# A change to a kernel

A Trainium2 kernel in Tile for eight cores. Each change is traced through the code before it is run; then its result is given, and at the end why.

## The inputs

From the reference program:

~~~python
kernel_name = 'mk_audio_tower_d1_tok_audfeat1024_r4_31e672'
~~~

The reference program's inputs, by name, type and shape, before any split over the cores:

~~~text
x: bfloat16 [32, 375, 80]
L0_tok_W1: bfloat16 [640, 256]
L0_tok_b1: bfloat16 [256]
L0_tok_W2: bfloat16 [256, 256]
L0_tok_b2: bfloat16 [256]
L0_tok_gamma: bfloat16 [256]
L0_tok_beta: bfloat16 [256]
L0_attn_kernel: bfloat16 [3, 16, 256, 64]
L0_attn_WO: bfloat16 [1, 1024, 256]
L0_ffn_shared_up: bfloat16 [1, 256, 1024]
L0_ffn_shared_down: bfloat16 [1, 1024, 256]
L0_ffn_routed_up: bfloat16 [8, 256, 1024]
L0_ffn_routed_down: bfloat16 [8, 1024, 256]
L0_ffn_router_w: bfloat16 [256, 8]
~~~

## The kernel

This version passes the check below.

~~~python
from contextlib import ExitStack
import concourse.bass as bass
import concourse.tile as tile
from concourse import mybir
from concourse.replica_groups import get_cc_xor_peer_info
BF = mybir.dt.bfloat16
F32 = mybir.dt.float32
ACT = mybir.ActivationFunctionType
ALU = mybir.AluOpType
AX = mybir.AxisListType
B, S, H, D = 4, 93, 16, 64
T = B * S
SB, NO = 96, 5
NB = 8 + NO
NS = 8 * SB + 64 * NO
NCH = (NS + 127) // 128
OFFS = [b * SB if b < 8 else 8 * SB + (b - 8) * 64 for b in range(NB + 1)]
PARTS = [(0, 192), (192, 320), (512, 256), (768, NS - 768)]
LINES = [(0, 512), (512, NS - 512)]
SG_AT = {8: (0,), 9: (1, 2), 10: (3, 4), 11: (5, 6), 12: (7, 8)}
SY_AT = {4: (0,), 5: (1,), 6: (2,), 7: (3,), 8: (4,), 9: (5,), 11: (6,)}
COMBINE_AT = {9: (0,), 10: (1, 2), 11: (3, 4), 12: (5, 6)}
GATED_AT = {5: (0,), 6: (1, 2), 7: (3, 4), 8: (5,)}
ST_DVE = (1, 3, 5, 7)
COPY_AT = {5: (3,)}
F16 = mybir.dt.float16
I32 = mybir.dt.int32
TT = 124
EPS = 1e-5
GROUPS = [list(range(8))]
def input_shard_spec():
    return {"x": (("core_a", "core_b", "hbm"), None, None)}
LIMIT = 40.0
def sync_dep(tc, inst, on, kind=mybir.DependencyClass.Sync):
    tc.add_manual_dep(inst.ins, on.ins.name, mybir.DependencyInfo(kind, mybir.DependencyReason.DATA), reason="order")
def kernel(tc, ins, outs):
    nc = tc.nc
    out = outs[0]
    with (
        tc.sbuf_pool(name="w", bufs=1) as wp,
        tc.sbuf_pool(name="s", bufs=1) as sp,
    ):
        es = ExitStack()
        ep = es.enter_context(tc.sbuf_pool(name="e", bufs=1))
        x = ins["x"]
        xs = ep.tile([94, B, 320], BF, name="xs", tag="t_d", bufs=1)
        nc.vector.memset(xs[64:94, :, 240:320], 0.0)
        nc.sync.dma_start(out=xs[0:93, :, :], in_=x[:, 0:372, :].rearrange("b (j f) d -> j b (f d)", f=4))
        CH = [(0, 107), (107, 107), (214, 106)]
        w1 = ep.tile([107, 3, 2, 256], BF, name="w1")
        W1 = ins["L0_tok_W1"].rearrange("(h r) n -> r h n", h=2)
        vec = ep.tile([4, 256], BF, name="vec")
        w2 = ep.tile([128, 2, 256], BF, name="w2")
        for c, (o, n) in enumerate(CH):
            (nc.sync if c == 1 else nc.scalar).dma_start(out=w1[0:n, c, :, :], in_=W1[o:o + n])
        nc.sync.dma_start(out=xs[93:94, :, 0:240], in_=x[:, 372:375, :].rearrange("b f d -> b (f d)").unsqueeze(0))
        for i, nm in enumerate(["L0_tok_b1", "L0_tok_b2", "L0_tok_gamma", "L0_tok_beta"]):
            (nc.scalar if i < 2 else nc.sync).dma_start(out=vec[i:i + 1, :], in_=ins[nm].rearrange("(a p) -> a p", a=1))
        nc.sync.dma_start(out=w2[:], in_=ins["L0_tok_W2"].rearrange("(k p) n -> p k n", p=128))
        nc.scalar.preload_act_table_set("natural_log_exp_and_others")
        wqk = ep.tile([128, 2, 2, 1024], BF, name="wqk")
        wqkv = ep.tile([128, 3, 16, 2, 64], BF, name="wqkv")
        wo = wp.tile([128, 8, 256], BF, name="wo")
        rw = wp.tile([128, 2, 8], BF, name="rw")
        up0 = wp.tile([128, 2, 1024], BF, name="up0")
        dn0 = wp.tile([128, 8, 256], BF, name="dn0")
        wr = wp.tile([128, 8, 4096], BF, name="wr")
        for i in range(3):
            nc.sync.dma_start(out=wqkv[:, i].rearrange("p h k d -> p h (k d)"),
                              in_=ins["L0_attn_kernel"][i].rearrange("h (p k) d -> p h (k d)", k=2))
        def late_loads(after):
            wov = ins["L0_attn_WO"][0].rearrange("(d p two) m -> two d p m", two=2, p=8)
            ds = [nc.sync.dma_start(out=wo[t * 64:(t + 1) * 64, :, :], in_=wov[t]) for t in range(2)]
            ds.append(nc.sync.dma_start(out=rw[:], in_=ins["L0_ffn_router_w"].rearrange("(k p) e -> p k e", p=128)))
            for e in range(9):
                us = ins["L0_ffn_shared_up"][0] if e == 0 else ins["L0_ffn_routed_up"][e - 1]
                dd = ins["L0_ffn_shared_down"][0] if e == 0 else ins["L0_ffn_routed_down"][e - 1]
                ds.append(nc.sync.dma_start(out=up0[:] if e == 0 else wr[:, e - 1, 0:2048].rearrange("p (k f) -> p k f", k=2),
                                            in_=us.rearrange("(k p) f -> p k f", p=128)))
                ds.append(nc.sync.dma_start(out=dn0[:] if e == 0 else wr[:, e - 1, 2048:4096].rearrange("p (k m) -> p k m", k=8),
                                            in_=dd.rearrange("(k p) m -> p k m", p=128)))
            for d in ds:
                sync_dep(tc, d, after)
        identf = wp.tile([128, 128], F32, name="identf")
        nc.gpsimd.memset(identf[:], 0.0)
        nc.gpsimd.affine_select(out=identf[:], in_=identf[:], compare_op=ALU.not_equal, fill=1.0, base=0,
                                pattern=[[-1, 128]], channel_multiplier=1)
        ident = wp.tile([128, 128], BF, name="ident")
        nc.vector.tensor_copy(ident[:], identf[:])
        ones = wp.tile([128, 128], BF, name="ones")
        nc.vector.memset(ones[:], 1.0)
        onesm = wp.tile([128, 128], BF, name="onesm")
        nc.vector.memset(onesm[:], 1.0 / 256)
        onesf = wp.tile([128, 1], F32, name="onesf")
        nc.vector.memset(onesf[:], 1.0)
        onesff = wp.tile([128, 128], F32, name="onesff")
        nc.vector.memset(onesff[:], 1.0)
        mhalf = wp.tile([128, 2], F32, name="mhalf")
        nc.vector.memset(mhalf[:], -0.5)
        epsc = wp.tile([128, 1], F32, name="epsc")
        nc.vector.memset(epsc[:], EPS)
        seli = wp.tile([32, 4], I32, name="seli")
        nc.gpsimd.iota(seli[:], [[-1, 4]], base=4, channel_multiplier=1)
        sel = wp.tile([32, 4], F32, name="sel")
        nc.vector.tensor_scalar(out=seli[:], in0=seli[:], scalar1=3, scalar2=None, op0=ALU.bitwise_and)
        nc.vector.tensor_scalar(out=sel[:], in0=seli[:], scalar1=0.0, scalar2=0.125, op0=ALU.is_equal, op1=ALU.mult)
        iotaS = wp.tile([128, NS], F16, name="iotaS")
        io8 = wp.tile([128, 8], F32, name="io8")
        io96 = wp.tile([128, 2, 8], F32, name="io96")
        io64 = wp.tile([128, 5], F32, name="io64")
        iob = wp.tile([1, NO], F32, name="iob")
        tri = wp.tile([128, 128], BF, name="tri")
        v = ep.tile([93, B, 16, 65], BF, name="v")
        def more_constants():
            nc.gpsimd.memset(v[:, :, :, 64:65], 1.0)
            nc.gpsimd.iota(iotaS[:], [[1, NS]], base=1, channel_multiplier=0, allow_small_or_imprecise_dtypes=True)
            nc.gpsimd.iota(io8[:], [[1, 8]], base=0, channel_multiplier=0, allow_small_or_imprecise_dtypes=True)
            for i in range(2):
                nc.gpsimd.iota(io96[:, i, :], [[SB, 8]], base=i, channel_multiplier=0, allow_small_or_imprecise_dtypes=True)
            nc.gpsimd.iota(io64[:], [[64, 5]], base=SB, channel_multiplier=0, allow_small_or_imprecise_dtypes=True)
            nc.gpsimd.iota(iob[:], [[1, NO]], base=0, channel_multiplier=0, allow_small_or_imprecise_dtypes=True)
            nc.gpsimd.memset(tri[:], 1.0)
            nc.gpsimd.affine_select(out=tri[:], in_=tri[:], compare_op=ALU.is_gt, fill=0.0, base=0,
                                    pattern=[[1, 128]], channel_multiplier=-1)
        more_constants()
        wsq = ep.tile([128, 2], F32, name="wsq")
        junk = ep.tile([128, 2048], BF, name="junk", tag="t_a", bufs=1)
        xT = ep.tile([107, 3, B, 94], BF, name="xT", tag="t_c", bufs=1)
        hhi = sp.tile([128, 2, T], BF, name="hhi")
        hlo = sp.tile([128, 2, T], BF, name="hlo")
        xn = sp.tile([128, 2, T], BF, name="xn")
        with tc.psum_pool(name="p1", bufs=1) as pp:
            pwm = pp.tile([128, 128], F32, name="pwm")
            def warm(n, after=None):
                for _ in range(n):
                    mm = nc.tensor.matmul(pwm[:], ones[:], ones[:], start=True, stop=True)
                    if after is not None:
                        sync_dep(tc, mm, after)
            warm(42)
            for c, (o, n) in enumerate(CH):
                pt = pp.tile([107, B, 94], BF, name="pt", bufs=2)
                for b in range(B):
                    nc.tensor.transpose(pt[0:n, b, :], xs[:, b, o:o + n], ident[0:94, 0:94])
                (nc.vector.tensor_copy if c != 1 else nc.scalar.copy)(xT[0:n, c, :, :], pt[0:n, :, :])
            pv = pp.tile([128, 4, 4], BF, name="pv", tag="sm")
            for m in range(2):
                nc.tensor.transpose(pv[:, m, :], vec[:, m * 128:(m + 1) * 128], ident[0:4, 0:4])
                nc.tensor.transpose(pv[:, 2 + m, :], vec[:, m:256:2], ident[0:4, 0:4])
            vecT = sp.tile([128, 4, 4], F32, name="vecT")
            nc.vector.tensor_copy(vecT[:], pv[:])
            h1f = ep.tile([128, 2, T], F32, name="h1f", tag="t_b", bufs=1)
            h1h = ep.tile([128, 2, T], BF, name="h1h", tag="t_e", bufs=1)
            h1l = ep.tile([128, 2, T], BF, name="h1l", tag="t_f", bufs=1)
            for m in range(2):
                ph = pp.tile([128, T], F32, name="ph", bufs=2)
                i = 0
                for c, (o, n) in enumerate(CH):
                    for hf in range(2):
                        nc.tensor.matmul(ph[:].rearrange("p (b s) -> p b s", b=B),
                                         w1[0:n, c, hf, m * 128:(m + 1) * 128],
                                         xT[0:n, c, :, hf:hf + 93], start=i == 0, stop=i == 5)
                        i += 1
                nc.scalar.activation(h1f[:, m, :], ph[:], ACT.Relu, bias=vecT[:, m, 0:1])
                nc.vector.tensor_copy(h1h[:, m, :], h1f[:, m, :])
                nc.vector.tensor_tensor(h1l[:, m, :], h1f[:, m, :], h1h[:, m, :], ALU.subtract)
            h2 = ep.tile([128, 2, T], F32, name="h2")
            st6 = ep.tile([128, 2, 6], F32, name="st6")
            mv = ep.tile([128, 2, 2], F32, name="mv")
            msm = ep.tile([128, 2], F32, name="msm")
            phs = [pp.tile([128, T], F32, name="ph", bufs=2) for m in range(2)]
            for m in range(2):
                ph = phs[m]
                i = 0
                for src in (h1h, h1l):
                    for k in range(2):
                        mm = nc.tensor.matmul(ph[:], w2[:, k, m:256:2], src[:, k, :], start=i == 0, stop=i == 3)
                        i += 1
                rl = nc.scalar.activation(h2[:, m, :], ph[:], ACT.Relu, bias=vecT[:, 2 + m, 1:2])
                nc.vector.bn_stats(st6[:, m, :], h2[:, m, :])
                nc.vector.bn_aggr(mv[:, m, :], st6[:, m, :])
            nc.vector.tensor_tensor(msm[:], mv[:, :, 0], mv[:, :, 0], ALU.mult)
            nc.vector.tensor_tensor(mv[:, :, 1], mv[:, :, 1], msm[:], ALU.add)
            ps4 = pp.tile([4, 128], F32, name="ps4", tag="sm")
            nc.tensor.transpose(ps4[:], mv[:].rearrange("p a b -> p (a b)"), identf[:])
            mine = ep.tile([4, 128], F32, name="mine")
            mi = nc.vector.tensor_copy(mine[:], ps4[:])
            every = ep.tile([32, 128], F32, name="every")
            with tc.collective(replica_groups=GROUPS, shared_outs=[every[:]], sems=1) as cc:
                (recv,) = cc.sems
                inc = cc.remote_dma_broadcast_einops(every[:], mine[:], remote_sem=recv, repeat="R p f -> S (R p) f")
                cc.wait_inc(recv, inc, acquire=[every[:]])
            for i in range(2):
                for k in range(2):
                    cpy = nc.vector.tensor_copy(wqk[:, i, k, :].rearrange("p (h d) -> p h d", d=64), wqkv[:, i, :, k, :])
                    sync_dep(tc, cpy, mi, mybir.DependencyClass.NoSync)
            for i in range(2):
                sq = nc.scalar.activation(junk[:], wqkv[:, i].rearrange("p h k d -> p (h k d)"), ACT.Square, accum_out=wsq[:, i:i + 1])
                sync_dep(tc, sq, rl, mybir.DependencyClass.NoSync)
            warm(14, after=mi)
            pg = pp.tile([128, 2, 2], F32, name="pg", tag="sm")
            nc.tensor.matmul(pg[:].rearrange("p a b -> p (a b)"), every[:], sel[:], start=True, stop=True)
            g = ep.tile([128, 2, 2], F32, name="g")
            gi = nc.vector.tensor_copy(g[:], pg[:])
            late_loads(gi)
            warm(38, after=gi)
            var = ep.tile([128, 2], F32, name="var")
            ab = ep.tile([128, 2, 2], F32, name="ab")
            nc.vector.tensor_tensor(var[:], g[:, :, 0], g[:, :, 0], ALU.mult)
            nc.vector.tensor_tensor(var[:], g[:, :, 1], var[:], ALU.subtract)
            nc.scalar.activation(var[:], var[:], ACT.Ln, bias=epsc[:])
            nc.scalar.activation(var[:], var[:], ACT.Exp, scale=-0.5)
            nc.vector.tensor_tensor(ab[:, 0, :], var[:], vecT[:, 2:4, 2], ALU.mult)
            nc.vector.tensor_tensor(ab[:, 1, :], g[:, :, 0], ab[:, 0, :], ALU.mult)
            nc.vector.tensor_tensor(ab[:, 1, :], vecT[:, 2:4, 3], ab[:, 1, :], ALU.subtract)
            hT = ep.tile([128, 2, T], F32, name="hT", tag="t_b", bufs=1)
            hsq = ep.tile([128, 2, T], BF, name="hsq", tag="t_c", bufs=1)
            for m in range(2):
                nc.vector.tensor_scalar(out=hhi[:, m, :], in0=h2[:, m, :], scalar1=ab[:, 0, m:m + 1], scalar2=ab[:, 1, m:m + 1],
                                        op0=ALU.mult, op1=ALU.add)
            nc.scalar.activation(hsq[:, 0, :], h2[:, 0, :], ACT.Square, scale=ab[:, 0, 0:1], bias=ab[:, 1, 0:1])
            nc.vector.tensor_tensor(hsq[:, 1, :], hhi[:, 1, :], hhi[:, 1, :], ALU.mult)
            for m in range(2):
                if m == 0:
                    nc.scalar.activation(hT[:, m, :], h2[:, m, :], ACT.Identity, scale=ab[:, 0, m:m + 1], bias=ab[:, 1, m:m + 1])
                else:
                    nc.vector.tensor_scalar(out=hT[:, m, :], in0=h2[:, m, :], scalar1=ab[:, 0, m:m + 1], scalar2=ab[:, 1, m:m + 1],
                                            op0=ALU.mult, op1=ALU.add)
                nc.gpsimd.tensor_tensor(hlo[:, m, :], hT[:, m, :], hhi[:, m, :], ALU.subtract)
            pm = pp.tile([128, T], F32, name="pm")
            pq = pp.tile([128, T], F32, name="pq")
            for k in range(2):
                nc.tensor.matmul(pm[:], onesm[:], hhi[:, k, :], start=k == 0, stop=k == 1)
            for k in range(2):
                hq = nc.tensor.matmul(pq[:], onesm[:], hsq[:, k, :], start=k == 0, stop=k == 1)
            warm(34, after=hq)
            msq = ep.tile([128, T], F32, name="msq", tag="t_d", bufs=1)
            rstd = ep.tile([128, T], F32, name="rstd", tag="t_e", bufs=1)
            rstdb = ep.tile([128, T], BF, name="rstdb")
            cen = ep.tile([128, 2, T], BF, name="cen", tag="t_f", bufs=1)
            HV = [slice(0, 186), slice(186, 372)]
            for hs in HV:
                nc.scalar.activation(msq[:, hs], pm[:, hs], ACT.Square)
                nc.vector.tensor_tensor(rstd[:, hs], pq[:, hs], msq[:, hs], ALU.subtract)
                nc.scalar.activation(rstd[:, hs], rstd[:, hs], ACT.Ln, bias=epsc[:])
                nc.scalar.activation(rstdb[:, hs], rstd[:, hs], ACT.Exp, scale=-0.5)
            for m in range(2):
                nc.vector.tensor_tensor(cen[:, m, :], hT[:, m, :], pm[:], ALU.subtract)
            for hs in HV:
                nc.vector.tensor_tensor(xn[:, :, hs], cen[:, :, hs], rstdb[:, hs].unsqueeze(1).broadcast_to([128, 2, 186]), ALU.mult)
        flag = sp.tile([1, 1], F32, name="flag")
        fl2 = sp.tile([1, 1], I32, name="fl2")
        acc = sp.tile([128, 3, 256], F32, name="acc")
        allo = [sp.tile([128, 7, 256], BF, name=f"allo{t}") for t in range(3)]
        ob = sp.tile([128, 3, 256], BF, name="ob")
        xfb = sp.tile([128, 3, 256], BF, name="xfb")
        gs = sp.tile([128, 8, T], BF, name="gs")
        xf = sp.tile([128, 3, 256], F32, name="xf")
        oh = sp.tile([124, 3, 2, 8], F32, name="oh")
        ohs = sp.tile([124, 3, 2, 8], F32, name="ohs")
        mk = sp.tile([124, 3, 8], BF, name="mk")
        base1 = sp.tile([124, 3, 8], F32, name="base1")
        s1 = sp.tile([124, 3, 8], F32, name="s1")
        sl0 = sp.tile([124, 3, 2], F32, name="sl0")
        G = sp.tile([124, 3, NS], BF, name="G")
        def one_hot(part, t, sl):
            o, n = PARTS[part]
            ga = sp.tile([124, 576], BF, name="ga", bufs=3)
            gb = sp.tile([124, 576], BF, name="gb", bufs=3)
            nc.vector.tensor_scalar(out=ga[:, 0:n], in0=iotaS[0:124, o:o + n], scalar1=sl[:, t, 0:1], scalar2=None, op0=ALU.is_equal)
            nc.vector.tensor_scalar(out=gb[:, 0:n], in0=iotaS[0:124, o:o + n], scalar1=sl[:, t, 1:2], scalar2=None, op0=ALU.is_equal)
            nc.vector.tensor_tensor(G[:, t, o:o + n], ga[:, 0:n], gb[:, 0:n], ALU.add)
        xTh = sp.tile([128, 2, T], BF, name="xTh")
        lg = sp.tile([124, 3, 8], F32, name="lg")
        m8 = sp.tile([124, 3, 8], F32, name="m8")
        ix = sp.tile([124, 3, 8], mybir.dt.uint32, name="ix")
        def attn_tiles():
            return (ep.tile([128, 2, 8, T], BF, name="qk"), ep.tile([93, B, 1024], BF, name="an"), ep.tile([128, 8, T], BF, name="attnT", tag="t_a", bufs=1),
                    ep.tile([128, 2, T], BF, name="xTl"))
        TG = dict(ph="udA", pl="d")
        qk, an, attnT, xTl = attn_tiles()
        with tc.psum_pool(name="p2", bufs=1) as pp:
            def attn_pv(b, q, pT):
                for hv in range(2):
                    po = pp.tile([93, 2, 2, 65], F32, name="po", tag="A", bufs=3)
                    for j in range(2):
                        for par in range(2):
                            jj = q * 4 + hv * 2 + j
                            nc.tensor.matmul(po[:, j, par, :], pT[:, par, hv * 2 + j, :], v[:, b, jj * 2 + par, :], start=True, stop=True)
                    rc = ep.tile([93, 4], F32, name="rc", bufs=2)
                    pf = po[:].rearrange("p a b c -> p (a b) c")
                    nc.vector.reciprocal(rc[:], pf[:, :, 64])
                    h0 = q * 8 + hv * 4
                    nc.vector.tensor_tensor(an[:, b, h0 * 64:h0 * 64 + 256].rearrange("p (h d) -> p h d", d=64), pf[:, :, 0:64],
                                            rc[:].unsqueeze(2).broadcast_to([93, 4, 64]), ALU.mult)
            def attn_tr(b, p0=0, n=8):
                pt = pp.tile([128, 8, 94], BF, name="pt", tag="x", bufs=1)
                for p in range(p0, p0 + n):
                    nc.tensor.transpose(pt[:, p, 0:93], an[:, b, p * 128:(p + 1) * 128], ident[0:93, 0:93])
                nc.scalar.copy(attnT[:, p0:p0 + n, b * S:(b + 1) * S], pt[:, p0:p0 + n, 0:93])
            m2s, r2s, phs2, pxs = {}, {}, {}, {}
            def ln2_mm(t, lo=0, hi=12):
                ts = slice(t * TT, (t + 1) * TT)
                if lo == 0:
                    phs2[t] = pp.tile([124, 256], F32, name="ph", tag=TG["ph"][t], bufs=3 if TG["ph"][t] == "A" else 2)
                ph = phs2[t]
                for n in range(lo, hi):
                    if n < 4:
                        nc.tensor.matmul(ph[:, n % 2:256:2], (hhi if n < 2 else hlo)[:, n % 2, ts], ident[:], start=n == 0, stop=False)
                    else:
                        nc.tensor.matmul(ph[:], attnT[:, n - 4, ts], wo[:, n - 4, :], start=False, stop=n == 11)
            def ln2_stats(t):
                s6 = ep.tile([124, 6], F32, name="s6", bufs=2)
                m2 = m2s[t] = ep.tile([124, 2], F32, name="m2", bufs=3)
                r2 = r2s[t] = ep.tile([124, 1], F32, name="r2", bufs=3)
                nc.vector.bn_stats(s6[:], phs2[t][:])
                nc.vector.bn_aggr(m2[:], s6[:])
                nc.vector.tensor_scalar(out=r2[:], in0=m2[:, 1:2], scalar1=EPS, scalar2=None, op0=ALU.add)
                nc.gpsimd.tensor_tensor(r2[:], r2[:], mhalf[0:124, 0:1], ALU.pow)
            def ln2_xf(t):
                nc.vector.tensor_scalar(out=xf[0:124, t, :], in0=phs2[t][:], scalar1=m2s[t][:, 0:1], scalar2=r2s[t][:],
                                        op0=ALU.subtract, op1=ALU.mult)
                nc.scalar.copy(acc[0:124, t, :], phs2[t][:])
            def ln2_acc(t):
                nc.gpsimd.tensor_tensor(acc[0:124, t, :], acc[0:124, t, :], xf[0:124, t, :], ALU.add)
            def ln2_tr(t):
                ts = slice(t * TT, (t + 1) * TT)
                px = pp.tile([128, 2, TT], F32, name="px", tag="x", bufs=1)
                for k in range(2):
                    nc.tensor.transpose(px[:, k, :], xf[0:124, t, k * 128:(k + 1) * 128], identf[0:124, 0:124])
                nc.scalar.copy(xTh[:, :, ts], px[:])
                pxs[t] = px
            def ln2_xl(t):
                ts = slice(t * TT, (t + 1) * TT)
                nc.vector.tensor_tensor(xTl[:, :, ts], pxs[t][:], xTh[:, :, ts], ALU.subtract)
            def ln2_xb(t):
                nc.gpsimd.tensor_copy(xfb[0:124, t, :], xf[0:124, t, :])
            def ln2_lg(t):
                ts = slice(t * TT, (t + 1) * TT)
                pl = pp.tile([124, 8], F32, name="pl", tag=TG["pl"], bufs=3 if TG["pl"] == "A" else 2)
                i = 0
                for src in (xTh, xTl):
                    for k in range(2):
                        nc.tensor.matmul(pl[:], src[:, k, ts], rw[:, k, :], start=i == 0, stop=i == 3)
                        i += 1
                nc.vector.max(m8[:, t, :], pl[:])
                nc.vector.max_index(ix[:, t, :], m8[:, t, :], pl[:])
                return pl
            def keep_lg(t, pl):
                nc.scalar.copy(lg[:, t, :], pl[:])
            def project_qk():
                for j in range(8):
                    for i in range(2):
                        pq = pp.tile([128, T], F32, name="pq", tag="A", bufs=3)
                        for k in range(2):
                            nc.tensor.matmul(pq[:], wqk[:, i, k, j * 128:(j + 1) * 128], xn[:, k, :], start=k == 0, stop=k == 1)
                        (nc.vector.tensor_copy if i else nc.scalar.copy)(qk[:, i, j, :], pq[:])
            for t in range(3):
                nc.gpsimd.memset(allo[t][:], 0.0)
            project_qk()
            def v_half(b, j):
                pq = pp.tile([93, 512], F32, name="pvv", tag="A", bufs=3)
                for k in range(2):
                    nc.tensor.matmul(pq[:], xn[:, k, b * S:(b + 1) * S], wqkv[:, 2, 8 * j:8 * j + 8, k, :], start=k == 0, stop=k == 1)
                (nc.vector.tensor_copy if j else nc.scalar.copy)(v[:, b, 8 * j:8 * j + 8, 0:64], pq[:].rearrange("p (h d) -> p h d", d=64))
            lastexp = [None]
            scl = ep.tile([128, 1], F32, name="scl")
            def scores(b, q):
                bs = slice(b * S, (b + 1) * S)
                pss = [pp.tile([93, 512], F32, name=f"ps{par}", tag="ud"[par], bufs=2) for par in range(2)]
                for j in range(4):
                    for par in range(2):
                        rs = slice(par * 64, par * 64 + 64)
                        nc.tensor.matmul(pss[par][:, j * 93:j * 93 + 93], qk[rs, 1, q * 4 + j, bs], qk[rs, 0, q * 4 + j, bs],
                                         start=True, stop=True)
                pT = ep.tile([93, 2, 4, 93], BF, name="pT", bufs=3)
                for par in range(2):
                    lastexp[0] = nc.scalar.activation(pT[:, par].rearrange("p b c -> p (b c)"), pss[par][:, 0:372], ACT.Exp, scale=scl[0:93, :])
                return pT
            pw = pp.tile([128, 2], F32, name="pw", tag="x", bufs=1)
            nc.tensor.matmul(pw[:], onesff[:], wsq[:], start=True, stop=True)
            nrm = ep.tile([128, 2], F32, name="nrm")
            nc.vector.tensor_copy(nrm[:], pw[:])
            nc.vector.tensor_tensor(nrm[:, 0:1], nrm[:, 0:1], nrm[:, 1:2], ALU.mult)
            nc.vector.tensor_scalar(out=scl[:], in0=nrm[:, 0:1], scalar1=(LIMIT * 256 / 1.05) ** 2, scalar2=1.0 / 65536,
                                    op0=ALU.is_le, op1=ALU.mult)
            nc.vector.tensor_scalar(out=flag[:], in0=nrm[0:1, 0:1], scalar1=(LIMIT * 256 / 1.05) ** 2, scalar2=None, op0=ALU.is_gt)
            pTs = {}
            v_half(0, 0)
            for i in range(8):
                b, q = i // 2, i % 2
                pTs[i] = scores(b, q)
                if i < 7:
                    v_half((i + 1) // 2, (i + 1) % 2)
                if i in (3, 5, 7):
                    attn_tr(b - 1)
                if 1 <= i < 7:
                    attn_pv((i - 1) // 2, (i - 1) % 2, pTs.pop(i - 1))
            pre = nc.scalar.preload_act_table_set("gelu_and_others")
            sync_dep(tc, pre, lastexp[0], mybir.DependencyClass.NoSync)
            with tc.manual_schedule(engines={mybir.EngineType.PE, mybir.EngineType.Activation, mybir.EngineType.DVE, mybir.EngineType.Pool}):
                def fill(n):
                    pf = pp.tile([93, 2, 512], F32, name="ps", bufs=2)
                    for _ in range(n):
                        nc.tensor.matmul(pf[:, 0, :], ones[:, 0:93], wqk[:, 0, 0, 0:512], start=True, stop=True)
                def shared_up(t):
                    ts = slice(t * TT, (t + 1) * TT)
                    for h in (0, 4):
                        pu = pp.tile([128, 4, TT], F32, name="su", tag="u", bufs=2)
                        for f in range(4):
                            for k in range(2):
                                nc.tensor.matmul(pu[:, f, :], up0[:, k, (h + f) * 128:(h + f + 1) * 128], xTh[:, k, ts],
                                                 start=k == 0, stop=k == 1)
                        nc.scalar.activation(gs[:, h:h + 4, ts], pu[:], ACT.Gelu)
                def choices(t0, n):
                    ts = slice(t0, t0 + n)
                    nc.vector.tensor_tensor(oh[:, ts], io8[0:124, :].unsqueeze(1).unsqueeze(1).broadcast_to([124, n, 2, 8]),
                                            ix[:, ts, 0:2].unsqueeze(3).broadcast_to([124, n, 2, 8]), ALU.is_equal)
                    nc.vector.tensor_tensor(mk[:, ts], oh[:, ts, 0, :], oh[:, ts, 1, :], ALU.add)
                def static_slots(pq, t0, n):
                    ts = slice(t0, t0 + n)
                    nc.vector.tensor_tensor(base1[:, ts], pq[:], io96[0:124, 1:2, :].broadcast_to([124, n, 8]), ALU.add)
                    nc.vector.scalar_tensor_tensor(out=s1[:, ts], in0=pq[:], scalar=float(SB), in1=base1[:, ts], op0=ALU.is_lt, op1=ALU.mult)
                    nc.vector.tensor_tensor(ohs[:, ts], oh[:, ts], s1[:, ts].unsqueeze(2).broadcast_to([124, n, 2, 8]), ALU.mult)
                    nc.vector.tensor_reduce(sl0[:, ts], ohs[:, ts], AX.X, ALU.add)
                def fill(n):
                    pf = pp.tile([93, 512], F32, name="pf", tag="u", bufs=2)
                    for _ in range(n):
                        nc.tensor.matmul(pf[:], ones[:, 0:93], up0[:, 0, 0:512], start=True, stop=True)
                pls, pa = {}, {}
                def shared_down(t, lo=0, hi=8):
                    if lo == 0:
                        pa[t] = pp.tile([124, 256], F32, name=f"pa{t}", tag="A", bufs=3)
                    for f in range(lo, hi):
                        nc.tensor.matmul(pa[t][:], gs[:, f, t * TT:(t + 1) * TT], dn0[:, f, :], start=f == 0, stop=False)
                ln2_mm(0, 0, 8)
                attn_pv(3, 0, pTs.pop(6))
                ln2_mm(0, 8, 12)
                attn_pv(3, 1, pTs.pop(7))
                attn_tr(3, 0, 4)
                ln2_stats(0)
                ln2_mm(1)
                attn_tr(3, 4, 4)
                ln2_stats(1)
                ln2_xf(0)
                ln2_mm(2)
                ln2_tr(0)
                ln2_xf(1)
                ln2_stats(2)
                ln2_xl(0)
                fill(1)
                ln2_xf(2)
                pls[0] = ln2_lg(0)
                keep_lg(0, pls[0])
                ln2_tr(1)
                ln2_xl(1)
                shared_up(0)
                pls[1] = ln2_lg(1)
                choices(0, 2)
                keep_lg(1, pls[1])
                ln2_tr(2)
                for t in range(3):
                    ln2_xb(t)
                pq01 = pp.tile([124, 2, 8], F32, name="pq01", tag="d", bufs=2)
                nc.tensor.matmul(pq01[:], tri[0:124, 0:124], mk[:, 0:2, :], start=True, stop=False)
                nc.tensor.matmul(pq01[:, 1, :], ones[0:124, 0:124], mk[:, 0, :], start=False, stop=True)
                ln2_xl(2)
                shared_up(1)
                static_slots(pq01, 0, 2)
                pls[2] = ln2_lg(2)
                one_hot(0, 0, sl0)
                choices(2, 1)
                keep_lg(2, pls[2])
                shared_down(0, 0, 5)
                pq2 = pp.tile([124, 1, 8], F32, name="pq2", tag="d", bufs=2)
                for i, (a, t) in enumerate(((ones, 0), (ones, 1), (tri, 2))):
                    nc.tensor.matmul(pq2[:, 0, :], a[0:124, 0:124], mk[:, t, :], start=i == 0, stop=i == 2)
                one_hot(0, 1, sl0)
                static_slots(pq2, 2, 1)
                one_hot(0, 2, sl0)
                shared_up(2)
                shared_down(0, 5, 8)
                for t in range(3):
                    ln2_acc(t)
                pc = pp.tile([128, 8], F32, name="pc", tag="x", bufs=1)
                for t in range(3):
                    nc.tensor.matmul(pc[:], ones[0:124, :], mk[:, t, :], start=t == 0, stop=t == 2)
            es.close()
            ep = es.enter_context(tc.sbuf_pool(name="f", bufs=1))
            nc.gpsimd.memset(ob[96:128, :, :], 0.0)
            es2 = ExitStack()
            ET = mybir.EngineType
            es2.enter_context(tc.manual_schedule(engines={ET.PE, ET.Activation, ET.DVE, ET.Pool}))
            cmp = ep.tile([128, 8, 5], F32, name="cmp")
            nb = ep.tile([128, 8], F32, name="nb")
            ni = ep.tile([128, 8], F32, name="ni")
            en = ep.tile([128, 8], F32, name="en")
            st = ep.tile([128, 8], F32, name="st")
            sb = ep.tile([124, 3, 8], F32, name="sb")
            sl = ep.tile([124, 3, 2], F32, name="sl")
            def overflow_blocks():
                nc.vector.tensor_tensor(cmp[:], pc[:].unsqueeze(2).broadcast_to([128, 8, 5]),
                                        io64[:].unsqueeze(1).broadcast_to([128, 8, 5]), ALU.is_gt)
                nc.vector.tensor_reduce(nb[:], cmp[:], AX.X, ALU.add)
                nc.vector.tensor_tensor_scan(en[:], onesf[:].broadcast_to([128, 8]), nb[:], 0.0, ALU.mult, ALU.add)
                nc.vector.scalar_tensor_tensor(out=ni[:], in0=nb[:], scalar=64.0, in1=io96[:, 0, :], op0=ALU.mult, op1=ALU.add)
                nc.vector.tensor_scalar(out=st[:], in0=en[:], scalar1=64.0, scalar2=float(7 * SB), op0=ALU.mult, op1=ALU.add)
                nc.vector.tensor_tensor(st[:], st[:], ni[:], ALU.subtract)
            def all_slots():
                nc.vector.tensor_tensor(sb[:], base1[:], st[0:124, :].unsqueeze(1).broadcast_to([124, 3, 8]), ALU.add)
                nc.vector.scalar_tensor_tensor(out=sb[:], in0=s1[:], scalar=0.0, in1=sb[:], op0=ALU.is_equal, op1=ALU.mult)
                nc.vector.tensor_tensor(sb[:], sb[:], s1[:], ALU.add)
                nc.vector.tensor_tensor(ohs[:], oh[:], sb[:].unsqueeze(2).broadcast_to([124, 3, 2, 8]), ALU.mult)
                nc.vector.tensor_reduce(sl[:], ohs[:], AX.X, ALU.add)
            xg = ep.tile([128, 2, NS], BF, name="xg")
            def gather(oc, w):
                for m in range(2):
                    pg = pp.tile([128, 512], F32, name="pg", tag="d", bufs=2)
                    for t in range(3):
                        nc.tensor.matmul(pg[:, 0:w], xfb[0:124, t, m * 128:(m + 1) * 128], G[:, t, oc:oc + w], start=t == 0, stop=t == 2)
                    (nc.vector.tensor_copy if m else nc.scalar.copy)(xg[:, m, oc:oc + w], pg[:, 0:w])
            gather(*PARTS[0])
            shared_down(1, 0, 4)
            overflow_blocks()
            for t in range(3):
                one_hot(1, t, sl0)
            ce = ep.tile([1, NO, 8], F32, name="ce")
            be = ep.tile([1, NO], F32, name="be")
            bi = ep.tile([1, NO], I32, name="bi")
            nc.vector.tensor_tensor(ce[:], iob[:].unsqueeze(2).broadcast_to([1, NO, 8]),
                                    en[0:1, :].unsqueeze(1).broadcast_to([1, NO, 8]), ALU.is_ge)
            nc.vector.tensor_reduce(be[:], ce[:], AX.X, ALU.add)
            nc.vector.tensor_scalar(out=bi[:], in0=be[:], scalar1=7.0, scalar2=None, op0=ALU.min)
            nc.vector.scalar_tensor_tensor(out=fl2[:], in0=en[0:1, 7:8], scalar=float(NO), in1=flag[:], op0=ALU.is_gt, op1=ALU.max)
            ex = ep.tile([124, 3, 8], F32, name="ex")
            dn_ = ep.tile([124, 3, 8], F32, name="dn_")
            sm = ep.tile([124, 3], F32, name="sm")
            gt = ep.tile([124, 3, 2], F32, name="gt")
            ab2 = ep.tile([124, 3, 2], F32, name="ab2")
            def gates_0():
                nc.vector.tensor_tensor(ex[:], m8[:], m8[:, :, 0:1].broadcast_to([124, 3, 8]), ALU.subtract)
                nc.scalar.activation(ex[:], ex[:], ACT.Tanh, scale=0.5)
            def gates_a():
                nc.vector.tensor_scalar(out=dn_[:], in0=ex[:], scalar1=-1.0, scalar2=1.0, op0=ALU.mult, op1=ALU.add)
                nc.vector.reciprocal(dn_[:], dn_[:])
                nc.vector.scalar_tensor_tensor(out=ex[:], in0=ex[:], scalar=1.0, in1=dn_[:], op0=ALU.add, op1=ALU.mult)
            def gates_b():
                nc.vector.tensor_reduce(sm[:], ex[:], AX.X, ALU.add)
                nc.vector.reciprocal(sm[:], sm[:])
                nc.vector.tensor_tensor(gt[:], ex[:, :, 0:2], sm[:].unsqueeze(2).broadcast_to([124, 3, 2]), ALU.mult)
            def gates_c():
                dl = ep.tile([124, 3, 2], F32, name="dl")
                nc.vector.tensor_tensor(dl[:, :, 0], sl[:, :, 1], sl[:, :, 0], ALU.subtract)
                nc.vector.tensor_tensor(dl[:, :, 1], gt[:, :, 1], gt[:, :, 0], ALU.subtract)
                nc.vector.reciprocal(dl[:, :, 0], dl[:, :, 0])
                nc.vector.tensor_tensor(ab2[:, :, 0], dl[:, :, 0], dl[:, :, 1], ALU.mult)
                nc.vector.tensor_tensor(ab2[:, :, 1], ab2[:, :, 0], sl[:, :, 0], ALU.mult)
                nc.vector.tensor_tensor(ab2[:, :, 1], gt[:, :, 0], ab2[:, :, 1], ALU.subtract)
            Gg = ep.tile([124, 3, NS], BF, name="Gg")
            lis = {}
            def gate_line(i):
                o, n = LINES[i // 3]
                t = i % 3
                lis[i] = ep.tile([124, 576], BF, name="li", bufs=6)
                nc.gpsimd.tensor_scalar(out=lis[i][:, 0:n], in0=iotaS[0:124, o:o + n], scalar1=ab2[:, t, 0:1], scalar2=ab2[:, t, 1:2],
                                        op0=ALU.mult, op1=ALU.add)
            def gated(i):
                o, n = LINES[i // 3]
                nc.vector.tensor_tensor(Gg[:, i % 3, o:o + n], lis[i][:, 0:n], G[:, i % 3, o:o + n], ALU.mult)
            wbs = {}
            def copy_weights(o):
                wc = wbs[o] = ep.tile([128, 4096], BF, name="wc", bufs=NO)
                _, (ev,) = nc.values_load_multi_w_load_instructions(
                    bi[0:1, o:o + 1], engines=[ET.Pool], min_val=0, max_val=7,
                    skip_runtime_bounds_check_because="the value was clamped to 7 and counts from 0")
                nc.gpsimd.tensor_copy(wc[:], wr[:, ev, :])
            def copy_half(o, h):
                if h == 0:
                    wbs[o] = ep.tile([128, 4096], BF, name="wc", bufs=NO)
                _, (ev,) = nc.values_load_multi_w_load_instructions(
                    bi[0:1, o:o + 1], engines=[ET.DVE], min_val=0, max_val=7,
                    skip_runtime_bounds_check_because="the value was clamped to 7 and counts from 0")
                hs = slice(h * 2048, h * 2048 + 2048)
                nc.vector.tensor_copy(wbs[o][:, hs], wr[:, ev, hs])
            g1s = {}
            def weights(b):
                return wr[:, b, :] if b < 8 else wbs[b - 8][:]
            yT = ep.tile([128, 2, NS], BF, name="yT")
            def block_up(b):
                wb = weights(b)
                o, n = OFFS[b], OFFS[b + 1] - OFFS[b]
                g1s[b] = ep.tile([128, 8, SB], BF, name="g1", bufs=3)
                w = 4 if n > 64 else 8
                for h in range(0, 8, w):
                    pu = pp.tile([128, 512], F32, name="pub", tag="u", bufs=2)
                    for f in range(w):
                        for k in range(2):
                            nc.tensor.matmul(pu[:, f * n:f * n + n], wb[:, k * 1024 + (h + f) * 128:k * 1024 + (h + f + 1) * 128],
                                             xg[:, k, o:o + n], start=k == 0, stop=k == 1)
                    nc.scalar.activation(g1s[b][:, h:h + w, 0:n], pu[:, 0:w * n].rearrange("p (f n) -> p f n", n=n), ACT.Gelu)
            def block_down(b):
                wb = weights(b)
                o, n = OFFS[b], OFFS[b + 1] - OFFS[b]
                pd = pp.tile([128, 2, SB], F32, name="pd", tag="d", bufs=2)
                for m in range(2):
                    for f in range(8):
                        nc.tensor.matmul(pd[:, m, 0:n], wb[:, 2048 + f * 256 + m * 128:2048 + f * 256 + (m + 1) * 128], g1s[b][:, f, 0:n],
                                         start=f == 0, stop=f == 7)
                nc.vector.tensor_copy(yT[:, :, o:o + n], pd[:, :, 0:n])
            STs = {}
            def scatter_g(i):
                n = min(128, NS - i * 128)
                pt = pp.tile([128, 3, 128], BF, name="pt", tag="x", bufs=1)
                for t in range(3):
                    nc.tensor.transpose(pt[0:n, t, 0:TT], Gg[:, t, i * 128:i * 128 + n], ident[0:124, 0:124])
                STs[i] = ep.tile([128, 3, TT], BF, name="ST", bufs=NCH)
                (nc.vector.tensor_copy if i in ST_DVE else nc.scalar.copy)(STs[i][0:n], pt[0:n, :, 0:TT])
            def scatter_y(i):
                py = pp.tile([128, 2, 128], BF, name="py", tag="d", bufs=2)
                for m in range(2):
                    nc.tensor.transpose(py[:, m, :], yT[:, m, i * 128:i * 128 + 128], ident[:])
                ys[i] = ep.tile([128, 256], BF, name="y", bufs=NCH)
                nc.vector.tensor_copy(ys[i][:], py[:].rearrange("p a b -> p (a b)"))
            def last_down():
                wb = weights(NB - 1)
                pd = pp.tile([64, 256], F32, name="pdl", tag="d", bufs=2)
                for f in range(8):
                    nc.tensor.matmul(pd[:], g1s[NB - 1][:, f, 0:64], wb[:, 2048 + f * 256:2048 + (f + 1) * 256], start=f == 0, stop=f == 7)
                ys[NCH - 1] = ep.tile([128, 256], BF, name="y", bufs=NCH)
                nc.vector.tensor_copy(ys[NCH - 1][0:64], pd[:])
            def combine(i):
                n = min(128, NS - i * 128)
                for t in range(3):
                    nc.tensor.matmul(pa[t][:], STs[i][0:n, t, :], ys[i][0:n], start=False, stop=i == NCH - 1)
            for o in range(3):
                copy_weights(o)
            ys = {}
            for b in range(NB + 1):
                if b < NB:
                    block_up(b)
                if b == 0:
                    shared_down(1, 4, 8)
                    shared_down(2)
                if b in (1, 3, 7):
                    gather(*PARTS[(b + 3) // 3])
                if b < 3:
                    one_hot(2, b, sl0)
                if b == 2:
                    all_slots()
                if 3 <= b < 6:
                    one_hot(3, b - 3, sl)
                for i in SG_AT.get(b, ())[0:1]:
                    scatter_g(i)
                for i in COMBINE_AT.get(b, ()):
                    combine(i)
                if b == NB:
                    scatter_y(7)
                    last_down()
                elif b >= 1:
                    block_down(b - 1)
                if 1 <= b < 5:
                    (gates_0, gates_a, gates_b, gates_c)[b - 1]()
                if b == 4:
                    for i in range(6):
                        gate_line(i)
                for i in SG_AT.get(b, ())[1:]:
                    scatter_g(i)
                for i in SY_AT.get(b, ()):
                    scatter_y(i)
                for i in GATED_AT.get(b, ()):
                    gated(i)
                if b in (9, 10):
                    copy_half(4, b - 9)
                for o in COPY_AT.get(b, ()):
                    copy_weights(o)
            for i in (NCH - 2, NCH - 1):
                combine(i)
            for t in range(3):
                nc.vector.tensor_tensor(ob[0:124, t, :], pa[t][:], acc[0:124, t, :], ALU.add)
            es2.close()
        es.close()
        fl = nc.values_load(fl2[0:1, 0:1], min_val=0, max_val=1, skip_runtime_bounds_check_because="the comparison writes 0 or 1")
        with tc.If(fl > 0):
            ep = es.enter_context(tc.sbuf_pool(name="z", bufs=1))
            TG.update(ph="AAA", pl="A")
            with tc.psum_pool(name="pz", bufs=1) as pp:
                wqk = ep.tile([128, 2, 2, 1024], BF, name="wqk")
                wqkv = ep.tile([128, 3, 16, 2, 64], BF, name="wqkv")
                v = ep.tile([93, B, 16, 65], BF, name="v")
                nc.vector.memset(v[:, :, :, 64:65], 1.0)
                qk, an, attnT, xTl = attn_tiles()
                for i in range(3):
                    nc.sync.dma_start(out=wqkv[:, i].rearrange("p h k d -> p h (k d)"),
                                      in_=ins["L0_attn_kernel"][i].rearrange("h (p k) d -> p h (k d)", k=2))
                for i in range(2):
                    for k in range(2):
                        nc.vector.tensor_copy(wqk[:, i, k, :].rearrange("p (h d) -> p h d", d=64), wqkv[:, i, :, k, :])
                project_qk()
                for b in range(B):
                    bs = slice(b * S, (b + 1) * S)
                    for q in range(2):
                        v_half(b, q)
                    for q in range(2):
                        ps = pp.tile([93, 2, 512], F32, name="ps", bufs=2)
                        mx = ep.tile([93, 2, 4], F32, name="mx")
                        pe = ep.tile([93, 2, 4, 93], BF, name="pe")
                        for j in range(4):
                            for par in range(2):
                                rs = slice(par * 64, par * 64 + 64)
                                nc.tensor.matmul(ps[:, par, j * 93:j * 93 + 93], qk[rs, 0, q * 4 + j, bs], qk[rs, 1, q * 4 + j, bs],
                                                 start=True, stop=True)
                        nc.vector.tensor_reduce(mx[:], ps[:, :, 0:372].rearrange("p a (b c) -> p a b c", c=93), AX.X, ALU.max)
                        nc.vector.tensor_scalar(out=mx[:], in0=mx[:], scalar1=-1.0 / 65536, scalar2=None, op0=ALU.mult)
                        for par in range(2):
                            for j in range(4):
                                nc.scalar.activation(pe[:, par, j, :], ps[:, par, j * 93:j * 93 + 93], ACT.Exp, scale=1.0 / 65536,
                                                     bias=mx[:, par, j:j + 1])
                        pt = pp.tile([93, 8, 94], BF, name="fpt", tag="x", bufs=1)
                        pT = ep.tile([93, 2, 4, 93], BF, name="pT", bufs=2)
                        for par in range(2):
                            for j in range(4):
                                nc.tensor.transpose(pt[:, par * 4 + j, 0:93], pe[:, par, j, :], ident[0:93, 0:93])
                        for par in range(2):
                            nc.vector.tensor_copy(pT[:, par, :, :], pt[:, par * 4:par * 4 + 4, 0:93])
                        attn_pv(b, q, pT)
                    attn_tr(b)
                for t in range(3):
                    ln2_mm(t)
                    ln2_stats(t)
                    ln2_xf(t)
                    ln2_tr(t)
                    ln2_xl(t)
                    ln2_xb(t)
                    keep_lg(t, ln2_lg(t))
                    ln2_acc(t)
                ixf = ep.tile([124, 3, 2], F32, name="ixf")
                nc.vector.tensor_copy(ixf[:], ix[:, :, 0:2])
                oh = ep.tile([124, 3, 2, 8], F32, name="oh")
                nc.vector.tensor_tensor(oh[:], io8[0:124, :].unsqueeze(1).unsqueeze(1).broadcast_to([124, 3, 2, 8]),
                                        ixf[:].unsqueeze(3).broadcast_to([124, 3, 2, 8]), ALU.is_equal)
                gd = ep.tile([124, 3, 8], F32, name="gd")
                ex = ep.tile([124, 3, 8], F32, name="ex")
                sm = ep.tile([124, 3], F32, name="sm")
                nc.vector.tensor_tensor(gd[:], oh[:, :, 0, :], oh[:, :, 1, :], ALU.add)
                nc.vector.tensor_tensor(ex[:], lg[:], m8[:, :, 0:1].broadcast_to([124, 3, 8]), ALU.subtract)
                nc.scalar.activation(ex[:], ex[:], ACT.Exp)
                nc.vector.tensor_reduce(sm[:], ex[:], AX.X, ALU.add)
                nc.vector.reciprocal(sm[:], sm[:])
                nc.vector.tensor_tensor(gd[:], gd[:], ex[:], ALU.mult)
                nc.vector.tensor_tensor(gd[:], gd[:], sm[:].unsqueeze(2).broadcast_to([124, 3, 8]), ALU.mult)
                for e in range(9):
                    wu = up0[:].rearrange("p k f -> p (k f)") if e == 0 else wr[:, e - 1, 0:2048]
                    wd = dn0[:].rearrange("p f m -> p (f m)") if e == 0 else wr[:, e - 1, 2048:4096]
                    g1 = ep.tile([128, 8, T], BF, name="g1", bufs=2)
                    for f in range(8):
                        pu = pp.tile([128, 2, 512], F32, name="ps", bufs=2)
                        for k in range(2):
                            nc.tensor.matmul(pu[:, 0, 0:T], wu[:, k * 1024 + f * 128:k * 1024 + (f + 1) * 128], xTh[:, k, :],
                                             start=k == 0, stop=k == 1)
                        nc.scalar.activation(g1[:, f, :], pu[:, 0, 0:T], ACT.Gelu)
                    for t in range(3):
                        pd = pp.tile([124, 256], F32, name="pd", tag="A", bufs=3)
                        for f in range(8):
                            nc.tensor.matmul(pd[:], g1[:, f, t * TT:(t + 1) * TT], wd[:, f * 256:(f + 1) * 256], start=f == 0, stop=f == 7)
                        if e == 0:
                            nc.vector.tensor_tensor(acc[0:124, t, :], pd[:], acc[0:124, t, :], ALU.add)
                        else:
                            nc.vector.scalar_tensor_tensor(out=(ob if e == 8 else acc)[0:124, t, :], in0=pd[:], scalar=gd[:, t, e - 1:e],
                                                           in1=acc[0:124, t, :], op0=ALU.mult, op1=ALU.add)
            es.close()
        with tc.collective(replica_groups=GROUPS, shared_outs=[a[:] for a in allo], sems=3) as cc:
            for arm in tc.SwitchCoreId([mybir.EngineType.Pool], n=128):
                rank = arm.logical % 8
                base = arm.logical - rank
                if rank:
                    peer = get_cc_xor_peer_info(arm.logical, rank)
                    for t in range(3):
                        cc.remote_dma(allo[t][:, rank - 1, :], ob[:, t, :], remote_sem=cc.sems[t], pid=peer.peer_pid,
                                      routing_id=peer.peer_routing_id, dma_engine_mask=peer.peer_dma_mask)
                else:
                    cc.wait_entry_barrier(synchronizes=[a[:] for a in allo])
                    n = sum(get_cc_xor_peer_info(base + r, r).peer_dma_mask.bit_count() for r in range(1, 8))
                    for t in range(3):
                        cc.wait_inc(cc.sems[t], n, acquire=[allo[t][:]])
        ov = out.rearrange("b s d -> (b s) d").rearrange("(r i p) d -> p r i d", p=124, i=3)
        nc.scalar.dma_start(out=ov[:, 0], in_=ob[0:124, :, :])
        for t in range(3):
            (nc.scalar if t == 1 else nc.sync).dma_start(out=ov[:, 1:8, t], in_=allo[t][0:124, :, :])
~~~

## The check

Each version is built for the chip and then run in the instruction-level simulator with its race detector on. The run must end, and the outputs must be finite and agree with the reference within bounds. A version can fail by a data race, a semaphore race, a deadlock, NaN or inf, wrong values, a read of memory that it has not written, or a refusal by the build. The simulator fills memory that was never written with NaN and refuses most reads of bytes that still belong to an earlier tile. Tile gives a tile its slot at its first write; tiles of one tag take their slots in the order in which the code first writes them, while other ready work may be reordered; a deadlock over slots is found when the kernel is built.

## Change 1, to the kernel above

~~~diff
--- before.py
+++ after.py
@@ -15,14 +15,14 @@
 NS = 8 * SB + 64 * NO
 NCH = (NS + 127) // 128
 OFFS = [b * SB if b < 8 else 8 * SB + (b - 8) * 64 for b in range(NB + 1)]
-PARTS = [(0, 192), (192, 320), (512, 256), (768, NS - 768)]
+PARTS = [(0, SB), (SB, 512 - SB), (512, 256), (768, NS - 768)]
 LINES = [(0, 512), (512, NS - 512)]
 SG_AT = {8: (0,), 9: (1, 2), 10: (3, 4), 11: (5, 6), 12: (7, 8)}
 SY_AT = {4: (0,), 5: (1,), 6: (2,), 7: (3,), 8: (4,), 9: (5,), 11: (6,)}
 COMBINE_AT = {9: (0,), 10: (1, 2), 11: (3, 4), 12: (5, 6)}
 GATED_AT = {5: (0,), 6: (1, 2), 7: (3, 4), 8: (5,)}
 ST_DVE = (1, 3, 5, 7)
-COPY_AT = {5: (3,)}
+COPY_AT = {5: (2, 3)}
 F16 = mybir.dt.float16
 I32 = mybir.dt.int32
 TT = 124
@@ -451,34 +451,31 @@
                 ln2_xf(2)
                 pls[0] = ln2_lg(0)
                 keep_lg(0, pls[0])
+                fill(2)
                 ln2_tr(1)
                 ln2_xl(1)
                 shared_up(0)
                 pls[1] = ln2_lg(1)
-                choices(0, 2)
                 keep_lg(1, pls[1])
                 ln2_tr(2)
                 for t in range(3):
                     ln2_xb(t)
-                pq01 = pp.tile([124, 2, 8], F32, name="pq01", tag="d", bufs=2)
-                nc.tensor.matmul(pq01[:], tri[0:124, 0:124], mk[:, 0:2, :], start=True, stop=False)
-                nc.tensor.matmul(pq01[:, 1, :], ones[0:124, 0:124], mk[:, 0, :], start=False, stop=True)
+                fill(2)
                 ln2_xl(2)
+                pls[2] = ln2_lg(2)
+                choices(0, 3)
                 shared_up(1)
-                static_slots(pq01, 0, 2)
-                pls[2] = ln2_lg(2)
-                one_hot(0, 0, sl0)
-                choices(2, 1)
                 keep_lg(2, pls[2])
-                shared_down(0, 0, 5)
-                pq2 = pp.tile([124, 1, 8], F32, name="pq2", tag="d", bufs=2)
-                for i, (a, t) in enumerate(((ones, 0), (ones, 1), (tri, 2))):
-                    nc.tensor.matmul(pq2[:, 0, :], a[0:124, 0:124], mk[:, t, :], start=i == 0, stop=i == 2)
-                one_hot(0, 1, sl0)
-                static_slots(pq2, 2, 1)
-                one_hot(0, 2, sl0)
+                pq = pp.tile([124, 3, 8], F32, name="pq", tag="d", bufs=2)
+                nc.tensor.matmul(pq[:], tri[0:124, 0:124], mk[:], start=True, stop=False)
+                nc.tensor.matmul(pq[:, 1, :], ones[0:124, 0:124], mk[:, 0, :], start=False, stop=False)
+                for t in range(2):
+                    nc.tensor.matmul(pq[:, 2, :], ones[0:124, 0:124], mk[:, t, :], start=False, stop=t == 1)
+                static_slots(pq, 0, 3)
+                for t in range(3):
+                    one_hot(0, t, sl0)
                 shared_up(2)
-                shared_down(0, 5, 8)
+                shared_down(0)
                 for t in range(3):
                     ln2_acc(t)
                 pc = pp.tile([128, 8], F32, name="pc", tag="x", bufs=1)
@@ -520,9 +517,9 @@
                     (nc.vector.tensor_copy if m else nc.scalar.copy)(xg[:, m, oc:oc + w], pg[:, 0:w])
             gather(*PARTS[0])
             shared_down(1, 0, 4)
-            overflow_blocks()
             for t in range(3):
                 one_hot(1, t, sl0)
+            overflow_blocks()
             ce = ep.tile([1, NO, 8], F32, name="ce")
             be = ep.tile([1, NO], F32, name="be")
             bi = ep.tile([1, NO], I32, name="bi")
@@ -631,7 +628,7 @@
                 n = min(128, NS - i * 128)
                 for t in range(3):
                     nc.tensor.matmul(pa[t][:], STs[i][0:n, t, :], ys[i][0:n], start=False, stop=i == NCH - 1)
-            for o in range(3):
+            for o in range(2):
                 copy_weights(o)
             ys = {}
             for b in range(NB + 1):
@@ -639,8 +636,9 @@
                     block_up(b)
                 if b == 0:
                     shared_down(1, 4, 8)
+                    gather(*PARTS[1])
                     shared_down(2)
-                if b in (1, 3, 7):
+                if b in (3, 7):
                     gather(*PARTS[(b + 3) // 3])
                 if b < 3:
                     one_hot(2, b, sl0)
~~~

### Trace

**1. The hunks in order.**
- `PARTS`: the first two column ranges become (0, 96) and (96, 416). This touches `iotaS`, `ga`/`gb`, `G`, `pg` and `xg`.
- `COPY_AT`: {5: (2, 3)}, so overflow copy 2 on Pool moves to trip 5. This touches `wc`, `bi` and `wr`.
- Routing block: two `fill(2)` calls on tag "u" are added. `choices` and `static_slots` run once with n=3. One `pq` [124, 3, 8] on tag "d" replaces `pq01` and `pq2`. `pls[2]` is issued before `shared_up(1)`, and `shared_down(0)` becomes one call after `shared_up(2)`.
- `overflow_blocks()` moves behind `one_hot(1, t, sl0)`.
- `for o in range(2)` replaces range(3).
- `gather(*PARTS[1])` moves from trip 1 to trip 0, between the two shared-down calls.

**2. PARTS coverage.** The ranges are 0–96, 96–512, 512–768 and 768–1088. They are contiguous, and NS = 768 + 320 = 1088. `ga` and `gb` are 576 wide and the largest n is 416. `pg` is [128, 512] F32 and w = 416 needs 1664 bytes, inside one bank. `SB` is defined on a line above `PARTS`. The widths fit.

**3. Does each block read gathered columns?** `block_up(0)` reads `xg` 0–96, which `gather(*PARTS[0])` writes in full. `block_up(1)` reads 96–192 and comes after the trip-0 gather of 96–512. Blocks 2 to 4 end at 480. Block 5 reads 480–576 and needs part 2: `(b + 3) // 3` at b=3 is 2, so it is gathered in time. At b=7 the index is 3, covering 768–1088 before block 8. Removing b=1 drops only index 4//3 = 1, which is now called directly.

**4. G before each gather.** Part 0 gets `one_hot(0, t, sl0)` in the first scheduled section. Part 1 gets `one_hot(1, t, sl0)` before the loop, and the trip-0 gather follows it. Part 2 is written in trips 0 to 2 and gathered in trip 3. Part 3 is written in trips 3 to 5 and gathered in trip 7. `gated(0)` at trip 5 needs columns 0–512, which are parts 0 and 1. `gated(3)` at trip 7 needs 512–1088, complete after trip 5. No column of `G` is read unwritten.

**5. The merged prefix sum.** The first matmul, `tri` with `mk[:]`, has start=True over all 24 columns, so it clears the bank's bits and then sets them on those columns. `ones` with `mk[:, 0]` then adds to `pq[:, 1]`. `mk[:, 0]` and `mk[:, 1]` add to `pq[:, 2]`. The totals are tri·mk0, tri·mk1 + sum mk0, and tri·mk2 + sum mk0 + sum mk1, the same values as before. The Trainium skill states that a matmul without the first flag adds where the bit is set, and that the last flag has no effect. So leaving `pq[:, 1]` with stop=False does not change its numbers. Counts stay small integers, exact in fp32.

**6. Operands of the n=3 calls.** `choices(0, 3)` writes `oh[:, 0:3]` as [124, 3, 2, 8] from two SBUF inputs of that shape and fills all of `mk`. `ix[:, 0:3, 0:2]` needs `max_index` on all three tiles, and `pls[2] = ln2_lg(2)` stands just above. In `static_slots`, `pq[:]` is the only PSUM input of each DVE instruction, which keeps within the skill's limit of one PSUM tensor input. `base1`, `s1`, `ohs` and `sl0` are fully written for all three t. `all_slots` later reads `base1` and `s1`, complete.

**7. Tag "d", two slots: can order close a cycle?** First writes on PE run: `ph` of t=1, `pl0`, `pl1`, `pl2`, `pq`, then the `pg` tiles. `pl1` waits for `ph` of t=1, read by `ln2_stats(1)` and `ln2_xf(1)`, all earlier. `pl2` waits for `pl0`, read by max, max_index and `keep_lg(0)`, earlier. `pq` waits for `pl1`, read by `keep_lg(1)`, which ACT runs before the copy in `ln2_tr(2)`. The two `pg` tiles wait at worst for `keep_lg(2)` and the `s1` instruction. Every awaited reader lies earlier in its engine's order, so no cycle forms.

**8. Tag "u", two slots.** First writes run: `ph` of t=0, fill, fill, su0 twice, fill, su1 twice, su2 twice. A fill tile has no reader and is released by its own PE matmuls. The first new fill needs at worst `ph` of t=0, read by `ln2_xf(0)` and its ACT copy, earlier. The second needs at worst a Gelu of `shared_up(0)`, which ACT runs ahead of `keep_lg(1)`. That Gelu depends only on matmuls already issued. Fill reads `ones` and `up0`; `fill(1)` already waits for `up0`'s load. The second `def fill` is the one in force, so tag "ps" is never opened here.

**9. Tags "A" and "x".** `ph` of t=2 uses "A"; `pa0`, `pa1` and `pa2` follow and are held to the end, filling three slots. `pa2` needs at worst `ph` of t=2, read by `ln2_xf(2)` long before. Putting the `PARTS[1]` gather ahead of `shared_down(2)` uses "d" only. On "x", `px` of t=2 is read by `ln2_xl(2)` and the ACT copy before `pc`. `pc` is read by `overflow_blocks`, still far ahead of the first `scatter_g` at trip 8. The pool totals 3 + 1 + 2 + 2 = 8 banks, unchanged.

**10. Trip 0 as a wait chain.** PE runs `block_up(0)`, the rest of `shared_down(1)`, then the gather, which waits for `one_hot(1, 0..2)` on DVE. DVE reaches those right after the part-0 copy, needing only `sl0`. `overflow_blocks` behind them needs `pc`, whose matmuls precede the part-0 gather on PE. `en` is still written before `ce` and `fl2` read it, and `bi` before any Pool load. The gather's `pg` slots come free through the part-0 copies on ACT and DVE. Nothing waits on later work.

**11. Copies of overflow weights.** The order on Pool is copies 0 and 1, six gate lines at trip 4, then 2 and 3 at trip 5. `wc` has 5 slots for 5 tiles, so none is reused. Gate lines wait for `gates_c` on DVE at trip 4, which needs no overflow weights. `block_up(8)` uses `wbs[0]` and trip 10 uses `wbs[2]`, written under that name at trip 5. The dictionary entry exists before the lookup, and Tile orders the read after the copy.

**12. Weighing.** The riskiest new access is the accumulation into `pq[:, 1]` and `pq[:, 2]` without start. It is closed by the `tri` matmul with `start=True` over `pq[:]`. Next is `block_up(1)` on `xg` 96–192, closed by `gather(*PARTS[1])` in trip 0. Slot orders are acyclic and every range is covered, so the forecast is that this version should pass.

Verdict before the run: it passes the check (chance of passing: 93 in 100).

### Result

The version passed the check.

## Why change 1 passed

A near version read memory that it had not written, or went out of bounds:

~~~text
concourse.bass_interp.WorkerFailure: Worker process crashed during simulation: 1 (exit code 1), 2 (exit code 1), 3 (exit code 1), 4 (exit code 1), 5 (exit code 1), 6 (exit code 1), 7 (exit code 1), 8 (exit code 1)
Worker 1 raised RuntimeError: Attempt to read data for sbuf tensor xg_1105 (id: 132) accessed memory that's potentially conflicting with
- msq_443 (line 236, id: 55)
(The other workers' errors are in this exception's `raised`, and on stderr.)
~~~

From that version to this one:

~~~diff
--- before.py
+++ after.py
@@ -637,6 +637,7 @@
                 if b == 0:
                     shared_down(1, 4, 8)
+                    gather(*PARTS[1])
                     shared_down(2)
-                if b in (1, 3, 7):
+                if b in (3, 7):
                     gather(*PARTS[(b + 3) // 3])
                 if b < 3:
~~~

The place that could most easily have broken is `block_up(1)`, which reads `xg[:, k, o:o + n]` with o = 96 and n = 96. `PARTS[0]` is now `(0, SB)`, so the first gather writes columns 0–96 only; columns 96–512 come from `gather(*PARTS[1])`. In each trip of `for b in range(NB + 1)`, `block_up(b)` stands before the gather for `b in (…)`. The near version gathered part 1 in trip 1, after `block_up(1)` had read columns nobody had written. Its message fits: a read of `xg` found bytes still belonging to `msq`, a tile of pool "e", closed before pool "f" gave `xg` its place. The message does not name the instruction; `block_up(1)` is the first reader of those columns in code order.

This version calls `gather(*PARTS[1])` under `if b == 0:`, one trip earlier, and drops 1 from the tuple. In the kernel before the change `PARTS[0]` was `(0, 192)`, which covered blocks 0 and 1, so a gather in trip 1 came soon enough.

The deciding rule comes from the code order and the checker's message: the write of a tile's columns must stand ahead of their reader in program order. The remaining ranges hold: part 2 (512–768) is gathered in trip 3 before `block_up(5)`, part 3 in trip 7 before `block_up(8)`.

The trace in hindsight. The forecast was right. Step 3 decided it: `block_up(1)` reads 96–192 and "comes after the trip-0 gather of 96–512", exactly the line by which the failing near version differs; step 12 ranks this only second, behind the `pq` accumulation. Recounted, the ranges give 96 + 416 + 256 + 320 = 1088, the tags 3 + 1 + 2 + 2 = 8 banks, and the slot chains of "d" and "u" follow the printed first writes. The pass settles, for the build, that the slot orders of steps 7 to 9 do not deadlock, and, for the simulator, the start=True bits of `pq` in step 5 and the moved copies of step 11; a run on a chip is not run.

To carry over. When a change narrows the first piece of a tile that is filled in pieces, list for each consumer the columns it reads and check that the piece covering them is written in an earlier trip, or above the consumer within the same loop trip.
